# A change to a kernel

A Trainium2 kernel in raw Bass. Each change is traced through the code before it is run; then its result is given, and at the end why.

## The inputs

From the reference program:

~~~python
kernel_name = 'mk_cond_resid_d4_seqx_r2_3bbf1d'
~~~

The reference program's inputs, by name, type and shape:

~~~text
x: float32 [128, 128, 2048]
cond_128: float32 [128, 128]
fside_S_0: float32 [128]
L0_cond_weight: float32 [128, 32, 9]
L0_cond_c_weight: float32 [128, 128]
L1_cond_W0: float32 [128, 128]
L1_cond_b0: float32 [128]
L1_cond_W1: float32 [128, 128]
L1_cond_b1: float32 [128]
L1_cond_W2: float32 [128, 8]
L1_cond_b2: float32 [8]
L1_cond_weight: float32 [8, 128, 128, 1]
L1_cond_bias_k: float32 [8, 128]
L2_cond_weight: float32 [128, 32, 9]
L2_cond_c_weight: float32 [128, 128]
L3_cond_W0: float32 [128, 128]
L3_cond_b0: float32 [128]
L3_cond_W1: float32 [128, 128]
L3_cond_b1: float32 [128]
L3_cond_W2: float32 [128, 8]
L3_cond_b2: float32 [8]
L3_cond_weight: float32 [8, 128, 128, 1]
L3_cond_bias_k: float32 [8, 128]
~~~

## The kernel

This version passes the check below. Parts that the changes do not touch are left out, as marked.

~~~python
from contextlib import ExitStack
import concourse.bass as bass
from concourse import mybir
F32 = mybir.dt.float32
ALU = mybir.AluOpType
ACT = mybir.ActivationFunctionType
AX = mybir.AxisListType
P = 128
GROUPS = 4
CG = P // GROUPS
PH = 4
PAR = 2
BLOCK = PH * PAR
BANK = 512
PB = 2
PRODUCTS = 4
ONLY_EVEN, BOTH, SIGNED, ONLY_ODD = range(PRODUCTS)
PROD_ORDER = (BOTH, SIGNED, ONLY_EVEN, ONLY_ODD)
A, B_HALF = 0, 1
LOWER, UPPER = slice(0, P // 2), slice(P // 2, P)
LEADING, TRAILING = (0, 1), (2, 3)
CONV_SIGNALS = 8
COPIES = 3
def conditioned_layers(nc, x, wide, bias_k, b2, experts, expert_rows, conv_w, out):
    B, C, L = x.shape
    PAIRS = B // PB
    EXPERTS = bias_k.shape[0]
    R = L // BLOCK
    ROW = R + 1
    XROW = L + BLOCK
    T = PB * ROW
    HALF = PH * T + 1
    SLICE = P * P // PH
    SETS = SLICE // BANK
    LEAD = 2
    assert C == P and B == P and PB * R == BANK and PAR * R == BANK and PAIRS > 4
    mix_dram = [nc.dram_tensor(f"mix_dram{m}", (B, P * P), F32).ap() for m in range(2)]
    with ExitStack() as ctx:
        def sb(name, shape, dtype=F32):
            return ctx.enter_context(nc.sbuf_tensor(name, shape, dtype))
        def sem(name):
            return ctx.enter_context(nc.semaphore(name))
# ... lines 43 to 46 left out
        shared = [sb(f"shared{v}", [P, 2, GROUPS, BANK]) for v in range(2)]
# ... lines 48 to 61 left out
        psum = ctx.enter_context(nc.psum_tensor("psum", [P, 2, 4, BANK], F32))
        rows = [diff2[:].rearrange("p n c -> p (n c)")[:, 0:SLICE], outb[:].rearrange("p b l -> p (b l)")]
        staging = y[1][:].rearrange("p j g b r -> p j (g b r)").rearrange("p j (r c) -> p j r c", r=PH)
        late_staging = shared[0][:]
        early = y[0][:].rearrange("p j g b r -> p (j g b r)").rearrange("p (n c) -> p n c", n=4)
        expert_sb = [early[:, m].rearrange("p (k o) -> p k o", k=EXPERTS) for m in range(2)]
        weighted = [early[:, 2 + m].rearrange("p (k o) -> p k o", k=EXPERTS) for m in range(2)]
        centre_taps = [mixw[v][:].rearrange("p b g o -> p (b g o)")[:, 0:BANK].rearrange("p (s c) -> p s c", s=PH)
                       for v in range(2)]
        first_home = [shared[0][:, 0], shared[0][:, 1], shared[1][:, 0], shared[1][:, 1], staging[:, 0], staging[:, 1],
                      shared[1][:, 0], shared[1][:, 1]]
        FIRST_HALF = (A, A, B_HALF, A, B_HALF, A, B_HALF, A)
        ATT_BANK = ((A, 0), (B_HALF, 3))
        wide_at = [0]
        def field(cols):
            wide_at[0] += cols
            return wide_sb[:, wide_at[0] - cols:wide_at[0]]
# ... lines 79 to 90 left out
        rows_loaded = [sem(f"rows_loaded{m}") for m in range(2)]
# ... lines 92 to 103 left out
        bias_pe = sem("bias_pe")
        bias_ready = sem("bias_ready")
        agg_pe = sem("agg_pe")
        first_taken = sem("first_taken")
        first_stored = [sem(f"first_stored{j}") for j in range(SETS)]
        next_taken = [sem(f"next_taken{v}") for v in range(2)]
        agg_stored = [sem(f"agg_stored{v}") for v in range(2)]
        picked = sem("picked")
        x_loaded = sem("x_loaded")
        diff_ready = [sem(f"diff_ready{v}") for v in range(2)]
        conv_done = [sem(f"conv_done{v}") for v in range(2)]
        shared_ready = [sem(f"shared_ready{v}") for v in range(2)]
        sums_taken = [sem(f"sums_taken{v}") for v in range(2)]
        y_ready = [sem(f"y_ready{v}") for v in range(2)]
        mix_loaded = [sem(f"mix_loaded{m}") for m in range(2)]
        mix_done = [sem(f"mix_done{m}") for m in range(2)]
        x2_ready = sem("x2_ready")
        out_ready = sem("out_ready")
        out_stored = [sem(f"out_stored{b}") for b in range(PB)]
        SMALL_LOADS = 16 * 2
        MIX_LOADS = 16 * PH
        def whole(i):
            return isinstance(i, int)
        def pipeline(eng, step):
            step(0)
            step(1)
            with nc.Fori(2, PAIRS - 2, engines=[eng.engine], hint_back_edge=True) as i:
                step(i)
            for i in range(PAIRS - 2, PAIRS + 2):
                step(i)
        def has_front(i):
            return not (whole(i) and i >= PAIRS)
        def has_middle(i):
            return not (whole(i) and not 1 <= i <= PAIRS)
        def has_back(i):
            return not (whole(i) and i < 2)
        def has_next(i):
            return not (whole(i) and i + 1 >= PAIRS)
        def diff_of(v, kind):
            if v == 0:
                return diff0[:, PROD_ORDER.index(kind)]
            return {BOTH: diff2[:, 0], SIGNED: diff2[:, 1], ONLY_EVEN: diff0[:, 0], ONLY_ODD: diff0[:, 1]}[kind]
        block = ctx.enter_context(nc.Block())
        @block.sync
        def _(sp):
            def load_x(n):
                for b in range(PB):
                    sp.dma_start(xin[:, b * XROW + PH:b * XROW + PH + L], x[PB * n + b]).then_inc(x_loaded, 16)
            def load_taps(v):
                for d, into in enumerate((prod_w[v][:, ONLY_EVEN], centre_taps[v], prod_w[v][:, ONLY_ODD])):
                    sp.dma_start(into, conv_w[v][:, d]).then_inc(taps_loaded[v], 16)
            def load_rows(m):
                for k in range(EXPERTS + 1):
                    sp.dma_start(rows[m][k::CG, :], expert_rows[m][k]).then_inc(rows_loaded[m], 16)
            def columns_of(m, j):
                return mix_dram[m].rearrange("b (r c) -> b r c", r=PH)[:, :, j * BANK:(j + 1) * BANK]
            def store_next(sets, source):
                for j in sets:
                    sp.wait_ge(next_taken[j % 2], j // 2 + 1)
                    sp.dma_start(columns_of(1, j), source[:, j % 2]).then_inc(agg_stored[j % 2], 16)
            def load_mix(m, n):
                src = mix_dram[m].rearrange("b (g i o) -> i b g o", g=GROUPS, i=CG)
                for r in range(PH):
                    sp.dma_start(mixw[m][CG * r:CG * (r + 1)], src[:, bass.ds(PB * n, PB)]
                                 ).then_inc(mix_loaded[m], 16)
            load_rows(0)
            sp.wait_ge(par_loaded, 16)
            load_taps(0)
            load_x(0)
            for j in range(SETS):
                sp.wait_ge(first_taken, j + 1)
                sp.dma_start(columns_of(0, j), first_home[j]).then_inc(first_stored[j], 16)
                if j == 3:
                    load_taps(1)
                if j == 6:
                    load_rows(1)
            sp.wait_ge(taps_ready, 1)
            for j in range(SETS):
                sp.wait_ge(first_stored[j], 16)
            load_mix(0, 0)
            sp.wait_ge(diff_ready[0], PRODUCTS)
            load_x(1)
            def step(i):
                if whole(i) and i == 0:
                    store_next((0, 1), staging)
                    sp.wait_ge(mix_done[0], PB)
                    load_mix(0, 1)
                    store_next((2, 3), staging)
                if whole(i) and i == 1:
                    store_next((4, 5), staging)
                    store_next((6, 7), late_staging)
                    for v in range(2):
                        sp.wait_ge(agg_stored[v], 16 * SETS // 2)
                    sp.wait_ge(taps_ready, 2)
                    load_mix(1, 0)
                if has_back(i):
                    for b in range(PB):
                        sp.wait_ge(out_ready, PB * (i - 2) + b + 1)
                        sp.dma_start(out[PB * (i - 2) + b], outb[:, b, :]).then_inc(out_stored[b], 16)
                    if has_middle(i):
                        sp.wait_ge(mix_done[1], PB * (i - 1))
                        load_mix(1, i - 1)
                if not (whole(i) and i + 2 >= PAIRS):
                    sp.wait_ge(diff_ready[0], PRODUCTS * (i + 2))
                    load_x(i + 2)
                if has_next(i) and not (whole(i) and i == 0):
                    sp.wait_ge(mix_done[0], PB * (i + 1))
                    load_mix(0, i + 1)
            pipeline(sp, step)
            for b in range(PB):
                sp.wait_ge(out_stored[b], 16 * PAIRS)
        @block.gpsimd
        def _(pool):
            for b in range(PB):
                pool.memset(xin[:, b * XROW:b * XROW + PH], 0.0)
                e = pool.memset(xin[:, b * XROW + PH + L:(b + 1) * XROW], 0.0)
            e.then_inc(edges_clear, 1)
            pool.memset(x2[:], 0.0).then_inc(x2_clear, 1)
            pool.wait_ge(par_loaded, 16)
            step = [0]
            def done(ins):
                step[0] += 1
                ins.then_inc(taps_step, 1)
                pool.wait_ge(taps_step, step[0])
            for v in range(2):
                middle = centre_taps[v]
                w = prod_w[v]
                pool.wait_ge(taps_loaded[v], 16 * 3)
                for s in range(PH):
                    centre = middle[:, s, CG * s:CG * (s + 1)]
                    pool.tensor_tensor(centre, centre, small_eye, ALU.add)
                done(pool.tensor_tensor(w[:, SIGNED], w[:, ONLY_EVEN], w[:, ONLY_ODD], ALU.add))
                pool.tensor_scalar(middle, middle, 0.5, None, ALU.mult)
                done(pool.tensor_scalar(w[:, SIGNED], w[:, SIGNED], 0.5, None, ALU.mult))
                done(pool.tensor_tensor(w[:, BOTH], w[:, SIGNED], middle, ALU.add))
                pool.tensor_tensor(w[:, SIGNED], middle, w[:, SIGNED], ALU.subtract).then_inc(taps_ready, 1)
        @block.tensor
        def _(pe):
            pe.wait_ge(par_loaded, 16)
            pe.wait_ge(filled, 1)
            for m in range(2):
                pe.matmul(psum[:, A, m, 0:B], par[m]["w0"], emb_sb, start=True, stop=True).then_inc(mlp_pe, 1)
            for v in range(2):
                pe.matmul(psum[:, A, 2 + v, 0:B], ctx_sb[v], emb_sb, start=True, stop=True).then_inc(ctx_pe, 1)
            for m in range(2):
                pe.wait_ge(mlp_act, 1 + m)
                pe.matmul(psum[:, A, m, 0:B], par[m]["w1"], hid[m]["h"][:], start=True, stop=True).then_inc(mlp_pe, 1)
            pe.wait_ge(small_loaded, SMALL_LOADS)
            for m in range(2):
# ... lines 253 to 264 left out
            def bias_through_experts(m):
                pe.wait_ge(experts_loaded[m], 16)
                for n in range(2):
                    mm = pe.matmul(psum[:, B_HALF, 2 * m + n, :], hid[m]["beta"][:],
                                   expert_sb[m][:, PH * n:PH * (n + 1), :], start=True, stop=True)
                mm.then_inc(through_pe, 1)
            def finish_bias(m):
                pe.wait_ge(blended, m + 1)
                into = psum[:, B_HALF, 2 * m, 0:B]
                pe.matmul(into, hid[m]["h"][:], eye_sb, start=True, stop=False)
                pe.matmul(into, eye_sb, hid[m]["beta"][:], start=False, stop=False)
                pe.matmul(into, bias_k_sb[:, m, :], hid[m]["att_t"][0:EXPERTS, :], start=False, stop=True
                          ).then_inc(bias_pe, 1)
            def aggregate(m, j, half):
                for r in range(PH):
                    mm = pe.matmul(psum[:, half, r, :], hid[m]["att_t"][CG * r:CG * r + EXPERTS + 1, :],
                                   rows[m][CG * r:CG * r + EXPERTS + 1, j * BANK:(j + 1) * BANK],
                                   start=True, stop=True)
                mm.then_inc(agg_pe, 1)
            bias_through_experts(0)
            pe.wait_ge(att_t_ready, 1)
            pe.wait_ge(rows_loaded[0], 16 * (EXPERTS + 1))
            aggregate(0, 0, FIRST_HALF[0])
            pe.wait_ge(att_t_ready, 2)
            bias_through_experts(1)
            pe.wait_ge(first_taken, 1)
            aggregate(0, 1, FIRST_HALF[1])
            finish_bias(0)
            finish_bias(1)
            pe.wait_ge(bias_ready, 2)
            aggregate(0, 2, FIRST_HALF[2])
            for j in range(3, SETS):
                pe.wait_ge(first_taken, j - 1)
                aggregate(0, j, FIRST_HALF[j])
            def conv_tile(v, kind, half, s, g, cols, start=False, stop=False):
                at = slice(CG * g, CG * (g + 1))
                moving = diff_of(v, kind).rearrange("p (s b m) -> p s b m", s=PH, b=PB)[at, s, :, 0:R]
                return pe.matmul(psum[cols, half, g, :], prod_w[v][at, kind, s, cols], moving,
                                 start=start, stop=stop, skip_group_check=True)
            def wide_set(v, kind, half, s, groups, start=False, stop=False):
                for g in groups:
                    for cols in (LOWER, UPPER):
                        mm = conv_tile(v, kind, half, s, g, cols, start, stop)
                return mm
            def divided_set(v, s, groups):
                for g in groups:
                    mm = conv_tile(v, ONLY_EVEN, A, s, g, LOWER, stop=s == 1)
                    other = conv_tile(v, ONLY_ODD, B_HALF, s + 2, g, UPPER)
                return mm
            def conv(v, n, a_free, b_free, diffs, late):
                sem_a, count_a = a_free
                pe.wait_ge(taps_ready, v + 1)
                pe.wait_ge(diff_ready[v], diffs[0])
                pe.wait_ge(sem_a, count_a)
                wide_set(v, BOTH, A, 0, LEADING, start=True)
                late()
                wide_set(v, BOTH, A, 1, LEADING)
                wide_set(v, BOTH, A, 0, TRAILING, start=True)
                wide_set(v, BOTH, A, 2, LEADING)
                wide_set(v, BOTH, A, 1, TRAILING)
                wide_set(v, BOTH, A, 3, LEADING).then_inc(conv_done[v], 1)
                wide_set(v, BOTH, A, 2, TRAILING)
                sem_b, count_b = b_free
                pe.wait_ge(diff_ready[v], diffs[1])
                pe.wait_ge(sem_b, count_b)
                wide_set(v, SIGNED, B_HALF, 0, LEADING, start=True)
                wide_set(v, BOTH, A, 3, TRAILING).then_inc(conv_done[v], 1)
                for s in range(1, PH):
                    mm = wide_set(v, SIGNED, B_HALF, s, LEADING)
                    if s == PH - 1:
                        mm.then_inc(conv_done[v], 1)
                    wide_set(v, SIGNED, B_HALF, s - 1, TRAILING, start=s == 1)
                pe.wait_ge(diff_ready[v], diffs[2])
                pe.wait_ge(shared_ready[v], COPIES * n + 1)
                wide_set(v, ONLY_EVEN, A, 3, LEADING)
                wide_set(v, SIGNED, B_HALF, 3, TRAILING).then_inc(conv_done[v], 1)
                wide_set(v, ONLY_EVEN, A, 2, LEADING)
                wide_set(v, ONLY_EVEN, A, 3, TRAILING)
                pe.wait_ge(shared_ready[v], COPIES * n + 2)
                divided_set(v, 0, LEADING)
                wide_set(v, ONLY_EVEN, A, 2, TRAILING)
                divided_set(v, 1, LEADING).then_inc(conv_done[v], 1)
                pe.wait_ge(shared_ready[v], COPIES * n + 3)
                divided_set(v, 0, TRAILING)
                wide_set(v, ONLY_ODD, B_HALF, 0, LEADING)
                divided_set(v, 1, TRAILING).then_inc(conv_done[v], 1)
                wide_set(v, ONLY_ODD, B_HALF, 1, LEADING, stop=True).then_inc(conv_done[v], 1)
                wide_set(v, ONLY_ODD, B_HALF, 0, TRAILING)
            def conv_tail(v):
                wide_set(v, ONLY_ODD, B_HALF, 1, TRAILING, stop=True).then_inc(conv_done[v], 1)
            def mix_set(m, half, b, g, rows_at):
                for r in rows_at:
                    at = slice(CG * r, CG * (r + 1))
                    for cols in (LOWER, UPPER):
                        mm = pe.matmul(psum[cols, half, r, :], mixw[m][at, b, g, cols], y[m][at, :, g, b, :],
                                       start=g == 0, stop=g == GROUPS - 1)
                return mm
            def mix(m, n, a_free, a_free_trailing, b_free, late):
                pe.wait_ge(y_ready[m], 2 * n + 2)
                pe.wait_ge(mix_loaded[m], MIX_LOADS * (n + 1))
                pe.wait_ge(*a_free)
                mix_set(m, A, 0, 0, LEADING)
                late()
                mix_set(m, A, 0, 1, LEADING)
                pe.wait_ge(*a_free_trailing)
                mix_set(m, A, 0, 0, TRAILING)
                for g in range(2, GROUPS):
                    mix_set(m, A, 0, g, LEADING)
                    mix_set(m, A, 0, g - 1, TRAILING)
                pe.wait_ge(*b_free)
                mix_set(m, B_HALF, 1, 0, LEADING)
                mix_set(m, A, 0, GROUPS - 1, TRAILING).then_inc(mix_done[m], 1)
                for g in range(1, GROUPS):
                    mix_set(m, B_HALF, 1, g, LEADING)
                    mix_set(m, B_HALF, 1, g - 1, TRAILING)
            def mix_tail(m):
                mix_set(m, B_HALF, 1, GROUPS - 1, TRAILING).then_inc(mix_done[m], 1)
            def nothing():
                pass
            def front(i):
                if whole(i) and i == 0:
                    conv(0, 0, (first_taken, SETS), (first_taken, SETS - 1), (1, 2, 4), nothing)
                elif whole(i) and i == 1:
                    conv(0, 1, (next_taken[0], 2), (next_taken[1], 2),
                         (PRODUCTS + 1, PRODUCTS + 2, 2 * PRODUCTS), nothing)
                else:
                    conv(0, i, (x2_ready, PB * (i - 1) + 1), (x2_ready, PB * (i - 1) + 2),
                         (PRODUCTS * i + 3, PRODUCTS * i + 4, PRODUCTS * i + 4), lambda: mix_tail(0))
            def last(i):
                n = i - 2
                if has_front(i):
                    mix(1, n, (sums_taken[0], COPIES * i + 1), (sums_taken[0], COPIES * i + 2),
                        (sums_taken[0], COPIES * i + 3), lambda: conv_tail(0))
                elif has_middle(i):
                    mix(1, n, (x2_ready, PB * PAIRS - 1), (x2_ready, PB * PAIRS - 1), (x2_ready, PB * PAIRS),
                        lambda: mix_tail(0))
                else:
                    mix(1, n, (sums_taken[1], COPIES * n + 1), (sums_taken[1], COPIES * n + 2),
                        (sums_taken[1], COPIES * n + 3), nothing)
            def middle(i):
                n = i - 1
                diffs = (PRODUCTS * n + 1, PRODUCTS * n + 2, PRODUCTS * n + 4)
                if has_back(i):
                    conv(1, n, (out_ready, PB * (i - 2) + 1), (out_ready, PB * (i - 2) + 2), diffs,
                         lambda: mix_tail(1))
                else:
                    conv(1, n, (next_taken[0], 3), (next_taken[1], 3), diffs, nothing)
            def first_mix(i):
                if whole(i) and i < 2:
                    mix(0, i, (next_taken[0], 3 * i + 1), (next_taken[0], 3 * i + 1), (next_taken[1], 3 * i + 1),
                        nothing)
                else:
                    mix(0, i, (sums_taken[1], COPIES * (i - 1) + 1), (sums_taken[1], COPIES * (i - 1) + 2),
                        (sums_taken[1], COPIES * (i - 1) + 3), lambda: conv_tail(1))
            def two_more(j, a_free, b_free):
                if j == 0:
                    pe.wait_ge(rows_loaded[1], 16 * (EXPERTS + 1))
                pe.wait_ge(*a_free)
                aggregate(1, j, A)
                pe.wait_ge(*b_free)
                aggregate(1, j + 1, B_HALF)
            def step(i):
                if has_front(i):
                    front(i)
                if whole(i) and i < 2:
                    conv_tail(0)
                    two_more(4 * i, (sums_taken[0], COPIES * i + 2), (sums_taken[0], COPIES * i + 3))
                if has_back(i):
                    last(i)
                if has_middle(i):
                    middle(i)
                if whole(i) and i == PAIRS:
                    conv_tail(1)
                if whole(i) and i == 1:
                    conv_tail(1)
                    two_more(6, (sums_taken[1], 2), (sums_taken[1], 3))
                if has_front(i):
                    first_mix(i)
                if whole(i) and i == 0:
                    mix_tail(0)
                    two_more(2, (x2_ready, 1), (x2_ready, 2))
                if whole(i) and i == PAIRS + 1:
                    mix_tail(1)
            pipeline(pe, step)
        @block.scalar
        def _(act):
# ... lines 451 to 463 left out
            for m in range(2):
                act.wait_ge(max_ready, 1 + m)
                nc.scalar.activation(hid[m]["exp"][:], psum[:, A, 2 + m, 0:EXPERTS], ACT.Exp, bias=hid[m]["nmax"][:],
                                     accum_out=hid[m]["sum"][:]).then_inc(mlp_act, 1)
            for j in range(SETS):
                act.wait_ge(agg_pe, j + 1)
                if j >= 6:
                    act.wait_ge(first_stored[j - 4], 16)
                nc.scalar.copy(first_home[j], psum[:, FIRST_HALF[j], :, :]).then_inc(first_taken, 1)
            def stage_next(j):
                act.wait_ge(agg_pe, SETS + j + 1)
                if j == 6:
                    act.wait_ge(y_ready[0], 4)
                    into = late_staging[:, 0]
                else:
                    act.wait_ge(*((agg_stored[0], 16 * (j // 2)) if j else (first_stored[4], 16)))
                    into = staging[:, 0]
                nc.scalar.copy(into, psum[:, A, :, :]).then_inc(next_taken[0], 1)
            def take_sums(v, n):
                done = CONV_SIGNALS * n
                if not (whole(n) and n == 0):
                    act.wait_ge(y_ready[v], 2 * n)
                elif v == 0:
                    for j in range(2):
                        act.wait_ge(first_stored[j], 16)
                act.wait_ge(conv_done[v], done + 2)
                nc.scalar.copy(shared[v][:, 0], psum[:, A, :, :]).then_inc(shared_ready[v], 1)
                into = y[v][:].rearrange("p j g b m -> p j g (b m)")
                act.wait_ge(conv_done[v], done + 3)
                nc.scalar.copy(shared[v][:, 1, 0:2], psum[:, B_HALF, 0:2, :]).then_inc(shared_ready[v], 1)
                act.wait_ge(conv_done[v], done + 4)
                nc.scalar.copy(shared[v][:, 1, 2:4], psum[:, B_HALF, 2:4, :]).then_inc(shared_ready[v], 1)
                act.wait_ge(conv_done[v], done + 5)
                nc.scalar.copy(into[:, 0, 0:2], psum[:, A, 0:2, :]).then_inc(sums_taken[v], 1)
                act.wait_ge(conv_done[v], done + 6)
                nc.scalar.copy(into[:, 0, 2:4], psum[:, A, 2:4, :]).then_inc(sums_taken[v], 1)
                act.wait_ge(conv_done[v], done + 8)
                nc.scalar.copy(into[:, 1], psum[:, B_HALF, :, :]).then_inc(sums_taken[v], 1)
            def step(i):
                if not (whole(i) and i == 0):
                    if has_middle(i):
                        act.wait_ge(x2_ready, PB * i)
                    else:
                        act.wait_ge(out_ready, PB * (i - 2))
                act.wait_ge(bias_ready, 2)
                nc.scalar.copy(bias_now[:], bias_table[:, bass.ds(PB * i, (LEAD + 1) * PB), :]).then_inc(picked, 1)
                act.wait_ge(picked, i + 1)
                if has_front(i):
                    take_sums(0, i)
                if whole(i) and i <= 1:
                    stage_next(4 * i)
                if has_back(i):
                    n = i - 2
                    for b in range(PB):
                        act.wait_ge(mix_done[1], PB * n + b + 1)
                        if not (whole(i) and i == 2):
                            act.wait_ge(out_stored[b], 16 * n)
                        nc.scalar.activation(
                            outb[:, b, :].rearrange("p (m j r) -> p m j r", j=PAR, r=PH),
                            psum[:, b, :, :].rearrange("p r (j m) -> p m j r", j=PAR), ACT.Identity,
                            bias=bias_now[:, b, 1:2]).then_inc(out_ready, 1)
                if has_middle(i):
                    if whole(i) and i == 1:
                        for j in range(2):
                            act.wait_ge(agg_stored[j], 16 * (SETS // 2 - 1))
                    take_sums(1, i - 1)
                    if whole(i) and i == 1:
                        stage_next(6)
                if has_front(i):
                    if whole(i) and i == 0:
                        act.wait_ge(x2_clear, 1)
                    for b in range(PB):
                        act.wait_ge(mix_done[0], PB * i + b + 1)
                        into = x2[:].rearrange("p (j c) -> p j c", j=PAR)[:, :, 0:PH * T]
                        into = into.rearrange("p j (r b m) -> p j r b m", r=PH, b=PB)[:, :, :, b, 0:R]
                        nc.scalar.activation(into, psum[:, b, :, :].rearrange("p r (j m) -> p j r m", j=PAR),
                                             ACT.Identity, bias=bias_now[:, 2 * PB + b, 0:1]).then_inc(x2_ready, 1)
                if whole(i) and i == 0:
                    stage_next(2)
                if whole(i) and i == 1:
                    for j in range(2):
                        act.wait_ge(agg_stored[j], 16 * SETS // 2)
            pipeline(act, step)
        @block.vector
        def _(dve):
            chain = [0]
            def link(ins):
                chain[0] += 1
                ins.then_inc(dve_step, 1)
                dve.wait_ge(dve_step, chain[0])
            def diff_of_xin(n, kinds):
                dve.wait_ge(x_loaded, 16 * PB * (n + 1))
                eighths = xin[:].rearrange("p (m c) -> p c m", c=BLOCK)
                at = [eighths[:, PH * (q % 2):PH * (q % 2 + 1), q // 2:q // 2 + T - 1] for q in range(4)]
                make_diffs(0, at, kinds, lambda kind: diff_of(0, kind).rearrange(
                    "p (s c) -> p s c", s=PH)[:, :, 0:T - 1])
            def diff_of_x2(n, kinds):
                dve.wait_ge(x2_ready, PB * (n + 1))
                size = PH * T - 1
                at = [x2[:, start:start + size] for start in (HALF - 1, 0, HALF, 1)]
                make_diffs(1, at, kinds, lambda kind: diff_of(1, kind)[:, 0:size])
            def make_diffs(v, at, kinds, into):
                for kind in kinds:
                    in0, in1, op = {ONLY_EVEN: (at[0], at[2], ALU.subtract), BOTH: (at[1], at[2], ALU.add),
                                    SIGNED: (at[2], at[1], ALU.subtract), ONLY_ODD: (at[3], at[1], ALU.subtract)}[kind]
                    nc.vector.tensor_tensor(into(kind), in0, in1, op).then_inc(diff_ready[v], 1)
            nc.vector.memset(ones[:], 1.0).then_inc(filled, 1)
            for m in range(2):
                link(nc.vector.memset(hid[m]["att_t"][:], 1.0))
            nc.vector.memset(bias_table[:, 0:LEAD * PB, :], 0.0)
            link(nc.vector.memset(bias_table[:, LEAD * PB + B:, :], 0.0))
            dve.wait_ge(par_loaded, 16)
            for v in range(2):
                dve.wait_ge(ctx_pe, v + 1)
                nc.vector.tensor_scalar(hid[v]["beta"][:], psum[:, A, 2 + v, 0:B], fside_sb, None, ALU.add
                                        ).then_inc(beta_ready, 1)
            for m in range(2):
                dve.wait_ge(mlp_pe, 5 + m)
                nc.vector.tensor_reduce(hid[m]["nmax"][:], psum[:, A, 2 + m, 0:EXPERTS], AX.X, ALU.max,
                                        negate=True).then_inc(max_ready, 1)
            for m in range(2):
                h = hid[m]
                dve.wait_ge(mlp_act, 5 + m)
                link(nc.vector.reciprocal(h["inv"][:], h["sum"][:]))
                nc.vector.tensor_scalar(h["att"][:], h["exp"][:], h["inv"][:], None, ALU.mult).then_inc(att_ready, 1)
            for m in range(2):
                dve.wait_ge(mlp_pe, 7 + m)
                half, bank = ATT_BANK[m]
                for r in range(PH):
# ... lines 593 to 595 left out
            for m in range(2):
                dve.wait_ge(through_pe, m + 1)
                link(nc.vector.tensor_tensor(
                    weighted[m], psum[:, B_HALF, 2 * m:2 * m + 2, :].rearrange("p n (k o) -> p (n k) o", o=P),
# ... lines 600 to 602 left out
            for m in range(2):
                dve.wait_ge(bias_pe, m + 1)
                nc.vector.tensor_copy(bias_table[:, LEAD * PB:LEAD * PB + B, m], psum[:, B_HALF, 2 * m, 0:B]
                                      ).then_inc(bias_ready, 1)
            dve.wait_ge(edges_clear, 1)
            diff_of_xin(0, (BOTH, SIGNED, ONLY_EVEN, ONLY_ODD))
            def stage_next(j):
                dve.wait_ge(agg_pe, SETS + j + 1)
                if j == 7:
                    into = late_staging[:, 1]
                else:
                    dve.wait_ge(*((agg_stored[1], 16 * (j // 2)) if j > 1 else (first_stored[5], 16)))
                    into = staging[:, 1]
                nc.vector.tensor_copy(into, psum[:, B_HALF, :, :]).then_inc(next_taken[1], 1)
            def outputs(v, n):
                flat = y[v][:].rearrange("p j g b m -> p j (g b m)")
                kept = shared[v][:].rearrange("p j g c -> p j (g c)")
                dve.wait_ge(shared_ready[v], COPIES * n + 3)
                dve.wait_ge(sums_taken[v], COPIES * n + 2)
                nc.vector.tensor_tensor(flat[:, 0], flat[:, 0], kept[:, 1], ALU.subtract).then_inc(y_ready[v], 1)
                dve.wait_ge(sums_taken[v], COPIES * n + 3)
                nc.vector.tensor_tensor(flat[:, 1], flat[:, 1], kept[:, 0], ALU.add).then_inc(y_ready[v], 1)
            def step(i):
                if has_middle(i):
                    diff_of_x2(i - 1, (BOTH, SIGNED))
                    if has_front(i):
                        dve.wait_ge(conv_done[0], CONV_SIGNALS * i + 2)
                    diff_of_x2(i - 1, (ONLY_EVEN,))
                    if has_front(i):
                        dve.wait_ge(conv_done[0], CONV_SIGNALS * i + 4)
                    diff_of_x2(i - 1, (ONLY_ODD,))
                if has_front(i):
                    outputs(0, i)
                if whole(i) and i <= 1:
                    stage_next(4 * i + 1)
                if whole(i) and i == 0:
                    dve.wait_ge(conv_done[0], CONV_SIGNALS)
                    diff_of_xin(1, (BOTH, SIGNED))
                    stage_next(3)
                    diff_of_xin(1, (ONLY_EVEN, ONLY_ODD))
                elif has_next(i):
                    dve.wait_ge(conv_done[0], CONV_SIGNALS * i + 8)
                    diff_of_xin(i + 1, (ONLY_EVEN, ONLY_ODD))
                    if has_middle(i):
                        dve.wait_ge(conv_done[1], CONV_SIGNALS * (i - 1) + 6)
                    diff_of_xin(i + 1, (BOTH,))
                    if whole(i) and i == 1:
                        stage_next(7)
                    if has_middle(i):
                        dve.wait_ge(conv_done[1], CONV_SIGNALS * i)
                    diff_of_xin(i + 1, (SIGNED,))
                if has_middle(i):
                    outputs(1, i - 1)
            pipeline(dve, step)
def kernel(x, cond_128, fside_S_0, L0_cond_weight, L0_cond_c_weight, L1_cond_W0, L1_cond_b0, L1_cond_W1, L1_cond_b1,
# ... lines 658 to 664 left out
    def give(name, a):
        a = np.ascontiguousarray(a)
        arrays[name] = a
        return nc.dram_tensor(name, a.shape, mybir.dt.from_np(a.dtype), kind="ExternalInput").ap()
# ... lines 669 to 681 left out
    def expert_rows(w, eye):
        w = np.asarray(w)[..., 0].transpose(0, 2, 1)
        return np.concatenate([w, eye[None]], axis=0).reshape(w.shape[0] + 1, 4, -1)
    def expert_matrices(w):
        return np.asarray(w)[..., 0].transpose(2, 0, 1)
    def col(a):
        return np.asarray(a).reshape(-1, 1)
# ... lines 689 to 696 left out
    args = {
# ... lines 698 to 706 left out
        "out": nc.dram_tensor("out", x.shape, F32, kind="ExternalOutput").ap(),
# ... lines 708 to 712 left out
~~~

## The check

Each version is built for the chip and then run in the instruction-level simulator with its race detector on. The run must end, and the outputs must be finite and agree with the reference within bounds. A version can fail by a data race, a semaphore race, a deadlock, NaN or inf, wrong values, a read of memory that it has not written, or a refusal by the build. The simulator fills memory that was never written with NaN and refuses most reads of bytes that still belong to an earlier tile.

## Change 1, to the kernel above

~~~diff
--- before.py
+++ after.py
@@ -62,15 +62,16 @@
         psum = ctx.enter_context(nc.psum_tensor("psum", [P, 2, 4, BANK], F32))
         rows = [diff2[:].rearrange("p n c -> p (n c)")[:, 0:SLICE], outb[:].rearrange("p b l -> p (b l)")]
         staging = y[1][:].rearrange("p j g b r -> p j (g b r)").rearrange("p j (r c) -> p j r c", r=PH)
-        late_staging = shared[0][:]
         early = y[0][:].rearrange("p j g b r -> p (j g b r)").rearrange("p (n c) -> p n c", n=4)
         expert_sb = [early[:, m].rearrange("p (k o) -> p k o", k=EXPERTS) for m in range(2)]
         weighted = [early[:, 2 + m].rearrange("p (k o) -> p k o", k=EXPERTS) for m in range(2)]
         centre_taps = [mixw[v][:].rearrange("p b g o -> p (b g o)")[:, 0:BANK].rearrange("p (s c) -> p s c", s=PH)
                        for v in range(2)]
-        first_home = [shared[0][:, 0], shared[0][:, 1], shared[1][:, 0], shared[1][:, 1], staging[:, 0], staging[:, 1],
-                      shared[1][:, 0], shared[1][:, 1]]
-        FIRST_HALF = (A, A, B_HALF, A, B_HALF, A, B_HALF, A)
+        homes = [shared[0][:, 0], shared[0][:, 1], shared[1][:, 0], shared[1][:, 1],
+                 staging[:, 0], staging[:, 1], early[:, 0:2].rearrange("p n c -> p (n c)"),
+                 early[:, 2:4].rearrange("p n c -> p (n c)")]
+        homes = [h if len(h.shape) == 3 else h.rearrange("p (r c) -> p r c", r=PH) for h in homes]
+        IN_SHARED, IN_Y1, IN_Y0 = (slice(0, 2), slice(2, 4)), slice(4, 6), slice(6, 8)
         ATT_BANK = ((A, 0), (B_HALF, 3))
         wide_at = [0]
         def field(cols):
@@ -104,10 +105,8 @@
         bias_pe = sem("bias_pe")
         bias_ready = sem("bias_ready")
         agg_pe = sem("agg_pe")
-        first_taken = sem("first_taken")
-        first_stored = [sem(f"first_stored{j}") for j in range(SETS)]
-        next_taken = [sem(f"next_taken{v}") for v in range(2)]
-        agg_stored = [sem(f"agg_stored{v}") for v in range(2)]
+        agg_taken = sem("agg_taken")
+        agg_stored = [sem(f"agg_stored{j}") for j in range(2 * SETS)]
         picked = sem("picked")
         x_loaded = sem("x_loaded")
         diff_ready = [sem(f"diff_ready{v}") for v in range(2)]
@@ -122,6 +121,8 @@
         out_stored = [sem(f"out_stored{b}") for b in range(PB)]
         SMALL_LOADS = 16 * 2
         MIX_LOADS = 16 * PH
+        def half_of(j):
+            return A if j < 2 else 1 - j % 2
         def whole(i):
             return isinstance(i, int)
         def pipeline(eng, step):
@@ -157,10 +158,6 @@
                     sp.dma_start(rows[m][k::CG, :], expert_rows[m][k]).then_inc(rows_loaded[m], 16)
             def columns_of(m, j):
                 return mix_dram[m].rearrange("b (r c) -> b r c", r=PH)[:, :, j * BANK:(j + 1) * BANK]
-            def store_next(sets, source):
-                for j in sets:
-                    sp.wait_ge(next_taken[j % 2], j // 2 + 1)
-                    sp.dma_start(columns_of(1, j), source[:, j % 2]).then_inc(agg_stored[j % 2], 16)
             def load_mix(m, n):
                 src = mix_dram[m].rearrange("b (g i o) -> i b g o", g=GROUPS, i=CG)
                 for r in range(PH):
@@ -170,30 +167,25 @@
             sp.wait_ge(par_loaded, 16)
             load_taps(0)
             load_x(0)
-            for j in range(SETS):
-                sp.wait_ge(first_taken, j + 1)
-                sp.dma_start(columns_of(0, j), first_home[j]).then_inc(first_stored[j], 16)
-                if j == 3:
+            for j in range(2 * SETS):
+                m, part = divmod(j, SETS)
+                sp.wait_ge(agg_taken, j + 1)
+                sp.dma_start(columns_of(m, part), homes[part]).then_inc(agg_stored[j], 16)
+                if j == 1:
+                    load_rows(1)
+                if j == 9:
                     load_taps(1)
-                if j == 6:
-                    load_rows(1)
+                if j == 11:
+                    sp.wait_ge(diff_ready[0], PRODUCTS)
+                    load_x(1)
             sp.wait_ge(taps_ready, 1)
             for j in range(SETS):
-                sp.wait_ge(first_stored[j], 16)
+                sp.wait_ge(agg_stored[j], 16)
             load_mix(0, 0)
-            sp.wait_ge(diff_ready[0], PRODUCTS)
-            load_x(1)
             def step(i):
-                if whole(i) and i == 0:
-                    store_next((0, 1), staging)
-                    sp.wait_ge(mix_done[0], PB)
-                    load_mix(0, 1)
-                    store_next((2, 3), staging)
                 if whole(i) and i == 1:
-                    store_next((4, 5), staging)
-                    store_next((6, 7), late_staging)
-                    for v in range(2):
-                        sp.wait_ge(agg_stored[v], 16 * SETS // 2)
+                    for j in range(SETS, 2 * SETS):
+                        sp.wait_ge(agg_stored[j], 16)
                     sp.wait_ge(taps_ready, 2)
                     load_mix(1, 0)
                 if has_back(i):
@@ -206,7 +198,7 @@
                 if not (whole(i) and i + 2 >= PAIRS):
                     sp.wait_ge(diff_ready[0], PRODUCTS * (i + 2))
                     load_x(i + 2)
-                if has_next(i) and not (whole(i) and i == 0):
+                if has_next(i):
                     sp.wait_ge(mix_done[0], PB * (i + 1))
                     load_mix(0, i + 1)
             pipeline(sp, step)
@@ -284,18 +276,20 @@
             bias_through_experts(0)
             pe.wait_ge(att_t_ready, 1)
             pe.wait_ge(rows_loaded[0], 16 * (EXPERTS + 1))
-            aggregate(0, 0, FIRST_HALF[0])
+            aggregate(0, 0, half_of(0))
             pe.wait_ge(att_t_ready, 2)
             bias_through_experts(1)
-            pe.wait_ge(first_taken, 1)
-            aggregate(0, 1, FIRST_HALF[1])
+            pe.wait_ge(agg_taken, 1)
+            aggregate(0, 1, half_of(1))
             finish_bias(0)
             finish_bias(1)
             pe.wait_ge(bias_ready, 2)
-            aggregate(0, 2, FIRST_HALF[2])
-            for j in range(3, SETS):
-                pe.wait_ge(first_taken, j - 1)
-                aggregate(0, j, FIRST_HALF[j])
+            aggregate(0, 2, half_of(2))
+            for j in range(3, 2 * SETS):
+                if j == SETS:
+                    pe.wait_ge(rows_loaded[1], 16 * (EXPERTS + 1))
+                pe.wait_ge(agg_taken, j - 1)
+                aggregate(j // SETS, j % SETS, half_of(j))
             def conv_tile(v, kind, half, s, g, cols, start=False, stop=False):
                 at = slice(CG * g, CG * (g + 1))
                 moving = diff_of(v, kind).rearrange("p (s b m) -> p s b m", s=PH, b=PB)[at, s, :, 0:R]
@@ -383,13 +377,11 @@
                 pass
             def front(i):
                 if whole(i) and i == 0:
-                    conv(0, 0, (first_taken, SETS), (first_taken, SETS - 1), (1, 2, 4), nothing)
-                elif whole(i) and i == 1:
-                    conv(0, 1, (next_taken[0], 2), (next_taken[1], 2),
-                         (PRODUCTS + 1, PRODUCTS + 2, 2 * PRODUCTS), nothing)
+                    conv(0, 0, (agg_taken, 2 * SETS), (agg_taken, 2 * SETS - 1), (1, 2, 4), nothing)
                 else:
                     conv(0, i, (x2_ready, PB * (i - 1) + 1), (x2_ready, PB * (i - 1) + 2),
-                         (PRODUCTS * i + 3, PRODUCTS * i + 4, PRODUCTS * i + 4), lambda: mix_tail(0))
+                         (PRODUCTS * i + (1 if whole(i) and i == 1 else 3),
+                          PRODUCTS * i + (2 if whole(i) and i == 1 else 4), PRODUCTS * i + 4), lambda: mix_tail(0))
             def last(i):
                 n = i - 2
                 if has_front(i):
@@ -408,41 +400,25 @@
                     conv(1, n, (out_ready, PB * (i - 2) + 1), (out_ready, PB * (i - 2) + 2), diffs,
                          lambda: mix_tail(1))
                 else:
-                    conv(1, n, (next_taken[0], 3), (next_taken[1], 3), diffs, nothing)
+                    conv(1, n, (sums_taken[0], COPIES * i + 2), (sums_taken[0], COPIES * i + 3), diffs,
+                         lambda: conv_tail(0))
             def first_mix(i):
-                if whole(i) and i < 2:
-                    mix(0, i, (next_taken[0], 3 * i + 1), (next_taken[0], 3 * i + 1), (next_taken[1], 3 * i + 1),
-                        nothing)
+                if whole(i) and i == 0:
+                    mix(0, 0, (sums_taken[0], 1), (sums_taken[0], 2), (sums_taken[0], COPIES), lambda: conv_tail(0))
                 else:
                     mix(0, i, (sums_taken[1], COPIES * (i - 1) + 1), (sums_taken[1], COPIES * (i - 1) + 2),
                         (sums_taken[1], COPIES * (i - 1) + 3), lambda: conv_tail(1))
-            def two_more(j, a_free, b_free):
-                if j == 0:
-                    pe.wait_ge(rows_loaded[1], 16 * (EXPERTS + 1))
-                pe.wait_ge(*a_free)
-                aggregate(1, j, A)
-                pe.wait_ge(*b_free)
-                aggregate(1, j + 1, B_HALF)
             def step(i):
                 if has_front(i):
                     front(i)
-                if whole(i) and i < 2:
-                    conv_tail(0)
-                    two_more(4 * i, (sums_taken[0], COPIES * i + 2), (sums_taken[0], COPIES * i + 3))
                 if has_back(i):
                     last(i)
                 if has_middle(i):
                     middle(i)
                 if whole(i) and i == PAIRS:
                     conv_tail(1)
-                if whole(i) and i == 1:
-                    conv_tail(1)
-                    two_more(6, (sums_taken[1], 2), (sums_taken[1], 3))
                 if has_front(i):
                     first_mix(i)
-                if whole(i) and i == 0:
-                    mix_tail(0)
-                    two_more(2, (x2_ready, 1), (x2_ready, 2))
                 if whole(i) and i == PAIRS + 1:
                     mix_tail(1)
             pipeline(pe, step)
@@ -465,27 +441,20 @@
                 act.wait_ge(max_ready, 1 + m)
                 nc.scalar.activation(hid[m]["exp"][:], psum[:, A, 2 + m, 0:EXPERTS], ACT.Exp, bias=hid[m]["nmax"][:],
                                      accum_out=hid[m]["sum"][:]).then_inc(mlp_act, 1)
-            for j in range(SETS):
+            for j in range(2 * SETS):
                 act.wait_ge(agg_pe, j + 1)
-                if j >= 6:
-                    act.wait_ge(first_stored[j - 4], 16)
-                nc.scalar.copy(first_home[j], psum[:, FIRST_HALF[j], :, :]).then_inc(first_taken, 1)
-            def stage_next(j):
-                act.wait_ge(agg_pe, SETS + j + 1)
-                if j == 6:
-                    act.wait_ge(y_ready[0], 4)
-                    into = late_staging[:, 0]
-                else:
-                    act.wait_ge(*((agg_stored[0], 16 * (j // 2)) if j else (first_stored[4], 16)))
-                    into = staging[:, 0]
-                nc.scalar.copy(into, psum[:, A, :, :]).then_inc(next_taken[0], 1)
+                if j >= SETS:
+                    act.wait_ge(agg_stored[j - SETS], 16)
+                nc.scalar.copy(homes[j % SETS], psum[:, half_of(j), :, :]).then_inc(agg_taken, 1)
+            def last_stored(which):
+                for j in range(2 * SETS)[SETS:][which]:
+                    act.wait_ge(agg_stored[j], 16)
             def take_sums(v, n):
                 done = CONV_SIGNALS * n
                 if not (whole(n) and n == 0):
                     act.wait_ge(y_ready[v], 2 * n)
-                elif v == 0:
-                    for j in range(2):
-                        act.wait_ge(first_stored[j], 16)
+                else:
+                    last_stored(IN_SHARED[v])
                 act.wait_ge(conv_done[v], done + 2)
                 nc.scalar.copy(shared[v][:, 0], psum[:, A, :, :]).then_inc(shared_ready[v], 1)
                 into = y[v][:].rearrange("p j g b m -> p j g (b m)")
@@ -493,6 +462,8 @@
                 nc.scalar.copy(shared[v][:, 1, 0:2], psum[:, B_HALF, 0:2, :]).then_inc(shared_ready[v], 1)
                 act.wait_ge(conv_done[v], done + 4)
                 nc.scalar.copy(shared[v][:, 1, 2:4], psum[:, B_HALF, 2:4, :]).then_inc(shared_ready[v], 1)
+                if whole(n) and n == 0:
+                    last_stored((IN_Y0, IN_Y1)[v])
                 act.wait_ge(conv_done[v], done + 5)
                 nc.scalar.copy(into[:, 0, 0:2], psum[:, A, 0:2, :]).then_inc(sums_taken[v], 1)
                 act.wait_ge(conv_done[v], done + 6)
@@ -510,8 +481,6 @@
                 act.wait_ge(picked, i + 1)
                 if has_front(i):
                     take_sums(0, i)
-                if whole(i) and i <= 1:
-                    stage_next(4 * i)
                 if has_back(i):
                     n = i - 2
                     for b in range(PB):
@@ -523,12 +492,7 @@
                             psum[:, b, :, :].rearrange("p r (j m) -> p m j r", j=PAR), ACT.Identity,
                             bias=bias_now[:, b, 1:2]).then_inc(out_ready, 1)
                 if has_middle(i):
-                    if whole(i) and i == 1:
-                        for j in range(2):
-                            act.wait_ge(agg_stored[j], 16 * (SETS // 2 - 1))
                     take_sums(1, i - 1)
-                    if whole(i) and i == 1:
-                        stage_next(6)
                 if has_front(i):
                     if whole(i) and i == 0:
                         act.wait_ge(x2_clear, 1)
@@ -538,11 +502,6 @@
                         into = into.rearrange("p j (r b m) -> p j r b m", r=PH, b=PB)[:, :, :, b, 0:R]
                         nc.scalar.activation(into, psum[:, b, :, :].rearrange("p r (j m) -> p j r m", j=PAR),
                                              ACT.Identity, bias=bias_now[:, 2 * PB + b, 0:1]).then_inc(x2_ready, 1)
-                if whole(i) and i == 0:
-                    stage_next(2)
-                if whole(i) and i == 1:
-                    for j in range(2):
-                        act.wait_ge(agg_stored[j], 16 * SETS // 2)
             pipeline(act, step)
         @block.vector
         def _(dve):
@@ -606,14 +565,6 @@
                                       ).then_inc(bias_ready, 1)
             dve.wait_ge(edges_clear, 1)
             diff_of_xin(0, (BOTH, SIGNED, ONLY_EVEN, ONLY_ODD))
-            def stage_next(j):
-                dve.wait_ge(agg_pe, SETS + j + 1)
-                if j == 7:
-                    into = late_staging[:, 1]
-                else:
-                    dve.wait_ge(*((agg_stored[1], 16 * (j // 2)) if j > 1 else (first_stored[5], 16)))
-                    into = staging[:, 1]
-                nc.vector.tensor_copy(into, psum[:, B_HALF, :, :]).then_inc(next_taken[1], 1)
             def outputs(v, n):
                 flat = y[v][:].rearrange("p j g b m -> p j (g b m)")
                 kept = shared[v][:].rearrange("p j g c -> p j (g c)")
@@ -633,21 +584,15 @@
                     diff_of_x2(i - 1, (ONLY_ODD,))
                 if has_front(i):
                     outputs(0, i)
-                if whole(i) and i <= 1:
-                    stage_next(4 * i + 1)
                 if whole(i) and i == 0:
                     dve.wait_ge(conv_done[0], CONV_SIGNALS)
-                    diff_of_xin(1, (BOTH, SIGNED))
-                    stage_next(3)
-                    diff_of_xin(1, (ONLY_EVEN, ONLY_ODD))
+                    diff_of_xin(1, (BOTH, SIGNED, ONLY_EVEN, ONLY_ODD))
                 elif has_next(i):
                     dve.wait_ge(conv_done[0], CONV_SIGNALS * i + 8)
                     diff_of_xin(i + 1, (ONLY_EVEN, ONLY_ODD))
                     if has_middle(i):
                         dve.wait_ge(conv_done[1], CONV_SIGNALS * (i - 1) + 6)
                     diff_of_xin(i + 1, (BOTH,))
-                    if whole(i) and i == 1:
-                        stage_next(7)
                     if has_middle(i):
                         dve.wait_ge(conv_done[1], CONV_SIGNALS * i)
                     diff_of_xin(i + 1, (SIGNED,))
~~~

### Trace

1. The diff in order.
- Homes hunk: `late_staging`, `first_home` and `FIRST_HALF` go. `homes` has eight entries: four in `shared`, two in `staging` (`y[1]`), two in `early` (`y[0]`). `IN_SHARED`, `IN_Y1`, `IN_Y0` are slices.
- Semaphores: `agg_taken` and 16 `agg_stored[j]` replace `first_taken`, `first_stored`, `next_taken` and the two old `agg_stored`.
- `half_of(j)` picks the PSUM half.
- SP: `store_next` goes; one loop over 16 sets stores both layers. `load_rows(1)` moves to j == 1, `load_taps(1)` to j == 9, `load_x(1)` to j == 11. At i = 1 it waits for the stores of sets 8..15. `load_mix(0, 1)` becomes an ordinary `has_next` step.
- PE preamble: aggregates run for j = 0..15.
- PE `front`, `middle`, `first_mix` and `step`: new free semaphores and new `late` arguments; `two_more` and the direct calls of `conv_tail(0)`, `conv_tail(1)` at i < 2 and `mix_tail(0)` at i = 0 go.
- ACT: 16 copies into `homes`; `stage_next` goes; `last_stored` waits are added in `take_sums`.
- DVE: `stage_next` goes; all four differences at i = 0 are made together.

2. Shapes of `homes`. `y[0]` holds 2 * 4 * 512 = 4096 elements per partition, so `early` is [P, 4, 1024]. `early[:, 0:2]` flattens to 2048, then splits into [P, 4, 512]. `shared[0][:, 0]` is [P, 4, 512], and `staging[:, 0]` is too. All eight match `psum[:, half, :, :]`. SLICE = 4096 and SETS = 8, so `divmod(j, SETS)` gives m = 0 for j = 0..7 and m = 1 for j = 8..15, parts 0..7. These close by arithmetic.

3. Does `half_of` alternate safely? j = 0, 1 give A; j = 2 gives 1 (B); j = 3 gives A; j = 14 gives B; j = 15 gives A. `pe.wait_ge(agg_taken, j - 1)` before set j means sets 0..j-2 are copied; the previous set in the same half is j-2. For j = 3 that is set 1 and the value 2. For j = 8 it is set 6 and the value 7. For j = 15 it is set 13 and 14. No overwrite of an uncopied bank.

4. Homes 6 and 7 lie over `expert_sb` and `weighted`. ACT's copy 6 waits `agg_pe` 7. PE reached set 6 after both `bias_through_experts` calls and after `finish_bias(m)`, which waits `blended` for both m, and then `bias_ready` 2. The Trainium skill's page on the tensor engine states that matmuls complete in program order, so the expert reads are finished. The DVE lines that read `weighted` and increment `blended` are partly left out, but PE had to wait on that semaphore for both layers.

5. Reuse of homes in the second round: copy j = 8 waits `agg_stored[0]` at 16, copy 15 waits `agg_stored[7]`. Each store has its own semaphore, so a full 16 means that store landed. SP's store j waits `agg_taken` j+1. No cycle: PE set 15 needs `agg_taken` 14, ACT copy 13 needs `agg_stored[5]`, issued by SP after copy 5.

6. Can SP stall at j == 11 on `diff_ready[0]` 4? DVE makes the four differences after `bias_pe`, `edges_clear` and `x_loaded` 32; these depend on `finish_bias`, the Pool memsets and `load_x(0)`, all before set 11. SP continues. `load_x(1)` overwrites `xin` after the four reads are signalled; that is ordered. `load_rows(1)` at j == 1 writes `outb`, whose definition is left out; no printed earlier use of it exists, and PE waits `rows_loaded[1]` 144 before set 8.

7. First conv. `conv(0, 0, (agg_taken, 16), (agg_taken, 15), (1, 2, 4), nothing)`: last A set is 15, copied at count 16; last B set is 14, copied at 15. ACT `take_sums(0, 0)` waits `agg_stored[8]`, `[9]`, then `conv_done[0]` 2, 3, 4, with `agg_stored[14]`, `[15]` before the `y[0]` copies. SP issued all 16 stores without needing conv. These waits are met.

8. Count of `conv_done[0]` made inside `conv` for n = 0: BOTH 3 LEADING gives 1; BOTH 3 TRAILING 2; SIGNED 3 LEADING 3; SIGNED 3 TRAILING 4; `divided_set(v, 1, LEADING)` 5; `divided_set(v, 1, TRAILING)` 6; ONLY_ODD 1 LEADING with stop 7. The eighth comes only from `conv_tail(0)`. Who calls it at i = 0 now? The line `if whole(i) and i < 2: conv_tail(0) ...` is removed. `last(0)` and `middle(0)` do not run, as `has_back(0)` and `has_middle(0)` are false. Only `first_mix(0)` has it: `mix(0, 0, (sums_taken[0], 1), (sums_taken[0], 2), (sums_taken[0], COPIES), lambda: conv_tail(0))`.

9. Does `mix` reach `late()`? Its first line is `pe.wait_ge(y_ready[m], 2 * n + 2)`: `y_ready[0]` >= 2. `late()` comes after that wait, after `mix_loaded`, after `a_free`, and after one `mix_set`. So PE needs `y_ready[0]` = 2 before the eighth `conv_done[0]`.
Who brings `y_ready[0]` to 2? Only DVE's `outputs(0, 0)`. Its first increment waits `shared_ready[0]` 3 and `sums_taken[0]` 2: met. Its second comes after `dve.wait_ge(sums_taken[v], COPIES * n + 3)`: `sums_taken[0]` >= 3.
Who gives the third `sums_taken[0]`? ACT's last copy in `take_sums(0, 0)`, after `act.wait_ge(conv_done[v], done + 8)`: `conv_done[0]` >= 8.
State: PE waits at `y_ready[0]` 2 with value 1; DVE waits at `sums_taken[0]` 3 with value 2; ACT waits at `conv_done[0]` 8 with value 7. The increment to 8 lies behind PE's own wait. This is a closed cycle.

10. Does the steady pattern have the same shape? There `last(i)` calls `mix(1, n, ..., lambda: conv_tail(0))`, waiting `y_ready[1]`, the other layer, and `first_mix(i)` carries `conv_tail(1)` while it waits on `y_ready[0]`. Those cross layers, so the tail is never behind its own consumer. Only i = 0 pairs mix(0) with `conv_tail(0)`.

11. Remaining places, briefly. `middle(1)` runs `conv(1, 0, (sums_taken[0], 5), (sums_taken[0], 6), ..., conv_tail(0))`: value 5 needs `conv_done[0]` 14, made in conv, and 6 is waited after `late()`. `front(1)` carries `mix_tail(0)` behind `x2_ready` 1, which needs only `mix_done[0]` 1. With its differences made in order BOTH, SIGNED, the counts 5, 6, 8 match. SP's `load_mix(0, 1)` wait for `mix_done[0]` 2 comes after the i = 0 part of SP, and `mix_tail(0)` in `front(1)` gives it; this is never reached.

12. Weighing. The preamble's new sets, homes and stores are ordered in every printed line, so no race is found before the first mix. The cycle of step 9 does not depend on timing: with three engines in order and one producer for each semaphore, every schedule stops there at i = 0. The forecast is a deadlock at the first mix of layer 0.

Verdict before the run: it deadlocks (chance of passing: 2 in 100).

### Result

The version deadlocked.

~~~text
DeadlockException: Deadlock detected!
simulate(): machine quiescent with 7 timeline(s) still parked — deadlock:
  Core 0: DVE waits for ACT, ACT waits for PE, PE waits for DVE.
  The program has branches, so an instruction said to be still to come may never run.
  Core 0: DVE is stuck at I-2792 (TensorTensor, kernel.py:575): sums_taken0 (Sem151) is 2 and must be >= 3. ACT I-2473 (TensorCopy, kernel.py:472) would add 1, but ACT is stuck at it; 12 more instructions would add to it.
  Core 0: ACT is stuck at I-2473 (TensorCopy, kernel.py:472): conv_done0 (Sem147) is 7 and must be >= 8. PE I-556 (Matmult, kernel.py:296) would add 1, but comes 8 instructions after I-548, where PE is stuck; 32 more instructions would add to it.
  Core 0: PE is stuck at I-548 (EventSemaphore, just before kernel.py:353): y_ready0 (Sem153) is 1 and must be >= 2. DVE I-2792 (TensorTensor, kernel.py:575) would add 1, but DVE is stuck at it; 8 more instructions would add to it.
  Core 0: PL is stuck at I-2971 (EventSemaphore, just after kernel.py:231): barrier_Pool_Activation_PE_DVE_SP_gather (Sem96) is 0 and must be >= 4. SP I-2968 (Drain, just after kernel.py:194) would add 1, but comes 74 instructions after I-128, where SP is stuck; 3 more instructions would add to it.
  Core 0: SP is stuck at I-128 (DMACopy, kernel.py:152): diff_ready0 (Sem145) is 4 and must be >= 8. DVE I-2795 (TensorTensor, kernel.py:528) would add 1, but comes 2 instructions after I-2792, where DVE is stuck; 15 more instructions would add to it.
~~~

## Trying a fix

Step 9 found this cycle: DVE's `sums_taken0` 2 of 3, ACT's `conv_done0` 7 of 8, PE's `y_ready0` 1 of 2. SP's `diff_ready0` 4 of 8 follows from DVE. The repair must issue `conv_tail(0)` before `first_mix(0)` and remove it from that mix's `late`.

~~~diff
--- before.py
+++ after.py
@@ -405,5 +405,5 @@
             def first_mix(i):
                 if whole(i) and i == 0:
-                    mix(0, 0, (sums_taken[0], 1), (sums_taken[0], 2), (sums_taken[0], COPIES), lambda: conv_tail(0))
+                    mix(0, 0, (sums_taken[0], 1), (sums_taken[0], 2), (sums_taken[0], COPIES), nothing)
                 else:
                     mix(0, i, (sums_taken[1], COPIES * (i - 1) + 1), (sums_taken[1], COPIES * (i - 1) + 2),
@@ -412,4 +412,6 @@
                 if has_front(i):
                     front(i)
+                if whole(i) and i == 0:
+                    conv_tail(0)
                 if has_back(i):
                     last(i)
~~~

The tail brings `conv_done[0]` to 8 without a new wait, so `sums_taken[0]` 3 and `y_ready[0]` 2 follow. `mix_tail(0)` then runs once in `front(1)`, and `middle(1)` carries the next `conv_tail(0)` behind `sums_taken[0]` 5, which needs only `conv_done[0]` 14. Those counts close. The remaining risk is a race in the new handover from pair 0 to pair 1, which the stop hid; none shows in the printed lines. Chance of passing: 91 in 100.

The patched version passed the check.

The run confirms that the ring is gone and that the handover from pair 0 to pair 1 holds in the simulator; the patched version was not run on a chip. The patch cures the fault. It gives up no overlap that could have run, since pair 0's mix waits for `y_ready[0]` 2, which needs the tail. A call of `conv_tail(0)` in the first branch of `first_mix`, ahead of `mix`, would issue the same instructions in the same order. The forecast's "needs only `conv_done[0]` 14" is false: that ACT copy also follows `act.wait_ge(x2_ready, PB * i)` and other waits.

## Why change 1 failed

The deciding rule comes from the code, and both runs bear it out: an increment placed behind a wait that depends on it never arrives. Before the change, `step` at i = 0 called `conv_tail(0)` right after `front(0)`, ahead of `two_more` and `first_mix(0)`. A chip is harmed too, though the failing version was not run on one: the Trainium skill's page on debugging hangs names unsatisfiable semaphore waits as a usual cause of kernel-level hangs.

The trace in hindsight. Steps 8 and 9 decided it, and they hold.

Two side remarks in step 11 are false. "comes after the i = 0 part of SP": the wait for `mix_done[0]` 2 is inside SP's `step(0)`, under `if has_next(i)`, after `load_x(2)` with its wait for `diff_ready[0]` 8, where SP stopped. "needs only `mix_done[0]` 1": the first x2 copy also follows `act.wait_ge(x2_clear, 1)` and the earlier waits on ACT.

Steps 4 and 6 rest partly on left-out lines (`blended`, the definition of `outb`). The deadlock left the order after the stop untested; the patched version ran through it, and the check found no race there.

To carry over. When deferred work is moved into a callback of a later stage, check whether that stage's waits before the callback depend on the deferred increment, above all in the first trip, where the stage may belong to the same layer.
